# A change to a kernel

A Trainium2 kernel in raw Bass. Each change is traced through the code before it is run; then its result is given, and at the end why.

## The inputs

From the reference program:

~~~python
kernel_name = 'mk_decoder_postln_d1_seqx_r4_260e45'
~~~

The reference program's inputs, by name, type and shape:

~~~text
x: float32 [4, 512, 512]
ctx_1024: float32 [4, 512, 256]
L0_attn_w_qkv: float32 [512, 1536]
L0_attn_w_o: float32 [512, 512]
L0_xattn_Wq: float32 [128, 256]
L0_xattn_bq: float32 [128]
L0_xattn_Wk: float32 [128, 256]
L0_xattn_bk: float32 [128]
L0_ffn_w_gate: float32 [2048, 512]
L0_ffn_w_up: float32 [2048, 512]
L0_ffn_w_down: float32 [512, 2048]
~~~

## The kernel

This version passes the check below. Parts that the changes do not touch are left out, as marked.

~~~python
from contextlib import ExitStack
import numpy as np
import concourse.bass as bass
from concourse import mybir
F32 = mybir.dt.float32
F32R = mybir.dt.float32r
BF16 = mybir.dt.bfloat16
ALU = mybir.AluOpType
ACT = mybir.ActivationFunctionType
AX_X = mybir.AxisListType.X
P = 128
B, T, D = 4, 512, 512
C = 256
H, DH = 16, 32
HG = P // DH
NG = H // HG
TT = T // P
KD = D // P
KC = C // P
FF = 2048
FT = FF // P
NS = FF // 512
LN_EPS = 1e-5
Q_EPS = 1e-5
QB = 128.0
ROUND = float(3 << 22)
# ... lines 27 to 30 left out
CONST = {"ident": (0, 128), "mask_s": (128, 384), "mask_st": (384, 640), "h128": (640, 768), "h16": (768, 896)}
NCONST = 896
# ... lines 33 to 37 left out
def constants():
    c = np.zeros((P, NCONST), np.float32)
    row, col = np.arange(P)[:, None], np.arange(P)[None, :]
    c[:, 0:128] = np.eye(P)
    c[:, 128:256] = np.where(col > row, NEG, 0.0)
    c[:, 256:384] = NEG
    c[:, 384:512] = NEG
    c[:, 512:640] = np.where(col < row, NEG, 0.0)
    c[:, 640:768] = hadamard(P)
    c[:, 768:896] = np.kron(hadamard(FT), np.eye(P // FT))
    return c
class Order:
    def __init__(self, names):
        self.names = list(names)
        self.place = {n: i + 1 for i, n in enumerate(self.names)}
        assert len(self.place) == len(self.names)
        self.n = len(self.names)
    def after(self, name, turn=0, primed=0):
        return turn * self.n + (self.place[name] + primed)
def wait_apart(eng, semaphore, value, passed):
    eng.wait_ge(semaphore, value)
    eng.sem_inc(passed, 1)
def prepare_weights(nc, io, const, w, scratch):
    with ExitStack() as ctx:
        def sb(name, shape, dt):
# ... lines 63 to 135 stand in the diff
            def link(ins):
                links[0] += 1
                ins.then_inc(chain, 1)
                dve.wait_ge(chain, links[0])
            dve.memset(ones[:], 1.0).then_inc(consts_ready, 1)
            dve.memset(const["ones32"][:], 1.0)
            dve.wait_ge(small_loaded, 80)
# ... lines 143 to 184 stand in the diff
            ident = const["f32"][:, a:b]
            pe.wait_ge(small_loaded, 80)
            for i in range(2):
                for c in range(KC):
                    ins = pe.transpose(xw_ps[:, (i * KC + c) * P:(i * KC + c + 1) * P],
# ... lines 190 to 200 stand in the diff
                    for j in range(8):
                        if name == "down":
# ... lines 203 to 209 stand in the diff
W0, W1, M0, M1, S0, S1, OB, DB = range(8)
def attention_items():
    work = []
    turns = {}
    def bank_in(ring):
        turns[ring] = turns.get(ring, -1) + 1
# ... lines 216 to 230 left out
    for i in range(2):
        work.extend(item("proj", 0, i))
# ... lines 233 to 298 left out
def attention(nc, io, const, w, scratch):
    steps = attention_items()
    items = [(n, b) for n, b, k, parts in steps if k == parts - 1]
    banks = [Order(n for n, b in items if b == k) for k in range(6)]
    bank_of = {n: b for n, b in items if b is not None}
# ... lines 304 to 306 left out
    with ExitStack() as ctx:
        def sb(name, shape, dt):
            return ctx.enter_context(nc.sbuf_tensor(name, shape, dt))
        def sem(name):
            return ctx.enter_context(nc.semaphore(name))
        x_sb = sb("x_sb", [P, TT, D], F32)
        ctx_sb = sb("ctx_sb", [P, TT, C], F32)
        xT = [sb(f"xT_{h}", [P, KD, T], F32R) for h in ("hi", "lo")]
# ... lines 315 to 319 left out
        aT = [sb(f"aT_{h}", [P, TT, T], F32R) for h in ("hi", "lo")]
# ... lines 321 to 335 left out
        full = [sem(f"full{k}") for k in range(6)]
        emptied = [sem(f"emptied{k}") for k in range(6)]
        hi_ready = sem("hi_ready")
# ... lines 339 to 359 left out
        block = ctx.enter_context(nc.Block())
        def wait_full(eng, b, name):
            k = bank_of[name]
            eng.wait_ge(full[k], banks[k].after(name, b))
        def wait_emptied(eng, b, *names):
            for name in names:
                k = bank_of[name]
                eng.wait_ge(emptied[k], banks[k].after(name, b, primed=1))
        @block.sync
        def _(sp):
            def load_stacks(b, g):
                for i in range(2):
                    at = bank_of[("proj", g, i)]
                    wait_apart(sp, emptied[at], banks[at].after(("proj", g, i), b, primed=1), passed)
                if g >= 2:
                    last = ("st", g - 2, HG - 1, 2)
                    wait_apart(sp, full[bank_of[last]], banks[bank_of[last]].after(last, b), passed)
                halves_of_both = stage[:].rearrange("p i h t -> p (i h) t")
                for j in range(HG):
                    for place, pair in enumerate((slice(0, 3, 2), slice(0, 4, 3), slice(1, 3))):
                        sp.dma_start(stack[DH * place:DH * (place + 1), g % 2, :, j, :].bitcast(F32),
                                     halves_of_both[DH * j:DH * (j + 1), pair, :].bitcast(F32)).then_inc(stacks_loaded[g % 2], 16)
            def load_ctx(b):
# ... lines 383 to 390 stand in the diff
                        load_stacks(b, name[1] + 2)
                    if name == ("av_end", 0) and more:
                        k = bank_of[("ctxT", KC - 1)]
                        wait_apart(sp, full[k], banks[k].after(("ctxT", KC - 1), b), passed)
                        load_ctx(b + 1)
                    if name[0] == "xnorm":
                        t = name[1]
                        wait_apart(sp, x2_ready, tiles.after(t, b), passed)
                        sp.dma_start(scratch["x2"][bass.ds(b * TT + t, 1), :, :].rearrange("o p d -> (o p) d"),
                                     out_sb[:, t, :]).then_inc(x2_stored[t], 16)
                    if name[0] == "xadd" and more:
                        t = name[1]
                        k = bank_of[("xm", t)]
                        wait_apart(sp, emptied[k], banks[k].after(("xm", t), b, primed=1), passed)
# ... lines 405 to 408 left out
            with sp.Fori(0, B - 1) as b:
                body(b, True)
            body(B - 1, False)
            for t in range(TT):
                sp.wait_ge(x2_stored[t], 16 * B)
        @block.gpsimd
        def _(pool):
# ... lines 416 to 418 left out
            with pool.Fori(0, B) as b:
                for n in range(2 * TT):
                    t = n % TT
                    pool.wait_ge(var_ready, b * (2 * TT) + (n + 1))
                    pool.tensor_tensor(rstd[:, t:t + 1], moments[:, t, 1:2], eps[:], ALU.add).then_inc(eps_added, 1)
# ... lines 424 to 426 left out
        def _(act):
            with act.Fori(0, B) as b:
                for name, bank in items:
# ... lines 430 to 433 left out
                    if kind == "ctxT":
                        act.copy(ctxT[0][:, name[1], :], src[:, :]).then_inc(hi_ready, 1)
                    if kind == "xproj":
                        i = name[1]
                        act.activation(xqk[i][0], src[:, :], ACT.Identity, bias=w["bias"][:, i:i + 1]).then_inc(hi_ready, 1)
                    if kind == "xT":
                        act.copy(xT[0][:, name[1], :], src[:, :]).then_inc(hi_ready, 1)
                    if kind == "proj_out":
                        g, i = name[1:]
                        wait_full(act, b, ("proj", g, i))
                        if g and i == 0:
                            act.wait_ge(stacks_loaded[(g - 1) % 2], b * (2 * N_STACK) + ((g - 1) // 2 + 1) * N_STACK)
                        act.copy(stage[:, i, 0, :], ps[bank_of[("proj", g, i)]][:, :]).then_inc(hi_ready, 1)
                    if kind == "mt":
                        act.copy(stack[96:96 + HG, name[1] % 2, 0, 0, :], src[96:96 + HG, :]).then_inc(hi_ready, 1)
                    if kind == "aT":
                        act.copy(aT[0][:, name[1], :], src[:, :]).then_inc(hi_ready, 1)
                    if kind == "x1T":
                        t = name[1]
                        act.copy(xT[0][:, :, t * P:(t + 1) * P],
                                 src[:, :].rearrange("p (c l) -> p c l", c=KD)).then_inc(hi_ready, 1)
                    if kind == "o_out":
                        act.wait_ge(o_ready, b * NG + (name[1] + 2))
                        act.copy(oT[:, 0, name[1], :], o_f32[:]).then_inc(hi_ready, 1)
                    if kind == "v":
                        t = name[1]
                        wait_full(act, b, name)
                        act.copy(v_sb[:, t, :], src[:, :]).then_inc(emptied[bank], 1)
                    if kind == "energy":
                        t = name[1]
                        act.wait_ge(x_max_ready, energies.after(name, b))
                        act.activation(e_sb[:, t // 2, t % 2, :], src[:, :], ACT.Exp, bias=x_neg_max[:, t:t + 1],
                                       accum_out=x_sum[:, t:t + 1]).then_inc(emptied[bank], 1)
                    if kind == "st":
# ... lines 468 to 473 left out
                        act.activation(p_sb[:, u % 2, j, 0:n], src[:, 0:n], ACT.Exp, scale=SCALE).then_inc(emptied[bank], 1)
        @block.vector
        def _(dve):
            dve.memset(stack[96:128, :, 0, :, :].bitcast(F32), 0.0).then_inc(stack_ones, 1)
            a, _ = CONST["ident"]
            for j in range(HG):
                dve.tensor_copy(stack[96:128, :, 1, j, :],
                                const["f32"][96:128, a + 96 + j:a + 97 + j].to_broadcast([32, 2, T])).then_inc(stack_ones, 1)
            for k in range(6):
                dve.sem_inc(emptied[k], 1)
            dve.sem_inc(o_ready, 1)
            with dve.Fori(0, B) as b:
                links = [0]
                def link(ins):
                    links[0] += 1
                    ins.then_inc(chain, 1)
                    dve.wait_ge(chain, b * CHAIN + links[0])
                def lower(out, src, name):
                    dve.wait_ge(hi_ready, halves.after(name, b))
                    return dve.tensor_tensor(out[0], src, out[1], ALU.subtract)
                def row_moments(t, value):
                    links[0] += 1
                    dve.bn_stats(stats[:, t, :], value).then_inc(chain, 1)
# ... lines 497 to 501 left out
                for name, bank in items:
# ... lines 503 to 508 left out
                    if kind == "xproj":
                        i = name[1]
                        dve.wait_ge(hi_ready, halves.after(name, b))
                        done = dve.scalar_tensor_tensor(out=xqk[i][1], in0=src[:, :], scalar=w["bias"][:, i:i + 1],
                                                        in1=xqk[i][0], op0=ALU.add, op1=ALU.subtract)
# ... lines 514 to 516 left out
                    if kind == "proj_out":
                        g, i = name[1:]
                        at = bank_of[("proj", g, i)]
                        lower((stage[:, i, 1, :], stage[:, i, 0, :]), ps[at][:, :], name).then_inc(emptied[at], 1)
                    if kind == "mt":
                        dve.wait_ge(hi_ready, halves.after(name, b))
# ... lines 523 to 544 left out
                    if kind == "ms":
                        g, j, a = name[1:]
                        wait_full(dve, b, name)
                        if a == 0:
                            out, value = neg_max[:, 0:2, j], src[:, :].rearrange("p (t k) -> p t k", t=2)
                        else:
                            out, value = neg_max[:, a + 1, j:j + 1], src[:, 0:(384, 512)[a - 1]]
# ... lines 552 to 560 left out
                    if kind == "add":
                        t = name[1]
                        wait_full(dve, b, ("wo", t))
                        at = bank_of[("wo", t)]
# ... lines 565 to 570 left out
                    if kind == "xadd":
                        t = name[1]
                        wait_full(dve, b, ("xm", t))
                        at = bank_of[("xm", t)]
                        dve.tensor_tensor(out_sb[:, t, :], ps[at][:, :], x_sb[:, t, :], ALU.add).then_inc(emptied[at], 1)
# ... lines 576 to 582 left out
        def _(pe):
# ... lines 584 to 587 left out
            with pe.Fori(0, B) as b:
# ... lines 589 to 594 left out
                for name, bank, part, parts in steps:
                    kind = name[0]
                    out = ps[bank] if bank is not None else None
                    if bank is not None and part == 0:
                        pe.wait_ge(emptied[bank], banks[bank].after(name, b))
# ... lines 600 to 606 left out
                    if kind == "xproj":
                        i = name[1]
                        wait_emptied(pe, b, ("ctxT", KC - 2), ("ctxT", KC - 1))
                        for c in range(KC):
                            cols = slice((i * KC + c) * P, (i * KC + c + 1) * P)
# ... lines 612 to 628 left out
                    if kind == "proj":
                        g, i = name[1:]
                        cols = slice(i * D + g * P, i * D + (g + 1) * P)
                        wait_emptied(pe, b, ("xT", KD - 2), ("xT", KD - 1))
                        terms = [(c, l, r) for c in range(KD) for l, r in ((0, 1), (1, 0), (0, 0))]
                        each = len(terms) // parts
# ... lines 635 to 638 left out
                    if kind == "v":
                        t = name[1]
                        wait_emptied(pe, b, ("xT", KD - 2), ("xT", KD - 1))
# ... lines 642 to 644 left out
                    if kind == "ms":
# ... lines 646 to 649 left out
                        for t in ((0, 1), (2,), (3,))[a]:
                            n = max(256, (t + 1) * P)
                            at = 256 * t if a == 0 else 0
                            pe.matmul(out[:, at:at + n], q[:, t * P:(t + 1) * P], k[:, 0:n], start=True, stop=False)
                            lo, m = (0, 256) if t == 0 else (at + t * P, P)
# ... lines 655 to 660 left out
                    if kind == "st":
                        g, j, a = name[1:]
                        if a == 0 and j == 0:
                            pe.wait_ge(hi_ready, halves.after(("mt", g), b))
                            wait_emptied(pe, b, ("mt", g))
                        q, k = stack[:, g % 2, 0, j, :], stack[:, g % 2, 1, j, :]
                        for kt in ((0,), (1,), (2, 3))[a]:
                            n = (512, 384, 256, 256)[kt]
                            at = 256 if kt == 3 else 0
# ... lines 670 to 672 left out
                    if kind == "av":
# ... lines 674 to 676 left out
                        if u == 0:
                            pe.wait_ge(o_ready, b * NG + (g + 1))
                        wait_emptied(pe, b, ("st", g, HG - 2, u), ("st", g, HG - 1, u))
                        for kt in ((0,), (1,), (2, 3))[u]:
                            lo = 384 if kt == 3 else 0
# ... lines 682 to 689 left out
                    if kind == "wo":
                        t = name[1]
                        g = part
                        pe.wait_ge(o_lo_ready, b * NG + (g + 1))
                        ins = three_terms(out[:, :], [oT[:, h, g, t * P:(t + 1) * P] for h in range(2)],
                                          [w["o_hi"][:, g, :], w["o_lo"][:, g, :]], g == 0, g == NG - 1)
                    if kind == "x1T":
                        t = name[1]
                        pe.wait_ge(x1_ready, tiles.after(t, b))
                        for c in range(KD):
# ... lines 700 to 705 left out
                                              [h[:, c, :] for h in aT], c == 0, c == TT - 1)
                    if ins is not None and part == parts - 1:
                        ins.then_inc(full[bank], 1)
def feed_forward(nc, io, const, w, scratch):
    with ExitStack() as ctx:
        def sb(name, shape, dt):
# ... lines 712 to 720 stand in the diff
        x2qT = sb("x2qT", [P, KD, P], BF16)
        gated = sb("gated", [P, 2, 512], F32)
        inner = sb("inner", [P, 2, 512], F32)
        innerT = sb("innerT", [P, 2, 512], F32)
        y1 = sb("y1", [P, 2, FF], F32)
        y1T = sb("y1T", [P, 2, 512], F32)
        y2 = sb("y2", [P, 2, FF], F32)
        y2q = sb("y2q", [P, FF], BF16)
        y2qT = sb("y2qT", [P, FF], BF16)
        amax = sb("amax", [P, 2, 8], F32)
        row = sb("row", [P, 4, 8], F32)
        row2 = sb("row2", [P, 4, 8], F32)
        r_sb = sb("r_sb", [P, D], F32)
        out_sb = sb("ff_out", [P, 2, D], F32)
# ... lines 735 to 738 left out
        eps = sb("ff_eps", [P, 1], F32)
        gu_ps = [ctx.enter_context(nc.psum_tensor(f"gu_ps{k}", [P, 2, 512], F32)) for k in range(2)]
        t1_ps = ctx.enter_context(nc.psum_tensor("t1_ps", [P, 512], F32))
        h1_ps = ctx.enter_context(nc.psum_tensor("h1_ps", [P, 512], F32))
        t2_ps = ctx.enter_context(nc.psum_tensor("t2_ps", [P, 512], F32))
        h2_ps = ctx.enter_context(nc.psum_tensor("h2_ps", [P, 512], F32))
# ... lines 745 to 751 stand in the diff
        gu_full = sem("gu_full")
        gate_read = sem("gate_read")
        inner_ready = sem("inner_ready")
        t1_full, t1_free = sem("t1_full"), sem("t1_free")
        h1_full, h1_free = sem("h1_full"), sem("h1_free")
        t2_full, t2_free = sem("t2_full"), sem("t2_free")
# ... lines 758 to 773 left out
        N_QX = 7
        N_QY = 8
        out_rows = io["out"].rearrange("b (t p) d -> (b t) p d", p=P)
# ... lines 777 to 784 left out
                body(pair * 2 + 2, 0, True, True, True, True, True)
            for i in range(NTILES - 1, NTILES + LAG):
                lone(i)
        def after(per, tile, n=0):
            return tile * per + (n + 1)
        block = ctx.enter_context(nc.Block())
# ... lines 791 to 800 stand in the diff
                    wait_apart(sp, out_ready, i + (t + 1), passed)
                    sp.dma_start(out_rows[bass.ds(i + t, 1), :, :].rearrange("o p d -> (o p) d"),
                                 out_sb[:, t, :]).then_inc(out_stored[t], 16)
            for t in range(2):
                sp.wait_ge(out_stored[t], 16 + 16 * NTILES // 2)
        @block.gpsimd
        def _(pool):
# ... lines 808 to 810 left out
            with pool.Fori(0, NTILES) as i:
                pool.wait_ge(var_ready, i + 1)
                pool.tensor_tensor(rstd[:], moments[:, 1:2], eps[:], ALU.add).then_inc(eps_added, 1)
# ... lines 814 to 816 left out
        def _(act):
            def copy_x2qT(tile):
                act.wait_ge(xT_full, after(1, tile))
                act.copy(x2qT[:].rearrange("p c n -> p (c n)"), x2qT_ps).then_inc(xT_free, 1)
            def copy_t1(tile, n):
                act.wait_ge(t1_full, after(NS, tile, n))
                act.copy(innerT[:, n % 2, :], t1_ps[:, :]).then_inc(t1_free, 1)
            def copy_t2(tile, n):
                act.wait_ge(t2_full, after(NS, tile, n))
                act.copy(y1T[:, n % 2, :], t2_ps[:, :]).then_inc(t2_free, 1)
            def copy_y2qT(tile, n):
                act.wait_ge(y2qT_full, after(2, tile, n))
                act.copy(y2qT[:, n * 1024:(n + 1) * 1024], y2qT_ps).then_inc(y2qT_free, 1)
            def body(i, k, has_next, has_0, has_1, has_2, has_3):
                o = 1 - k
                def copy_h2(tile, half, n, older):
# ... lines 833 to 835 left out
                    act.copy(y2[:, half, n * 512:(n + 1) * 512], h2_ps[:, :]).then_inc(h2_free, 1)
                def silu(n):
                    act.wait_ge(gu_full, after(NS, i, n))
                    act.wait_ge(inner_ready, i * NS + (n + 1))
                    act.activation(gated[:, n % 2, :], gu_ps[n % 2][:, 0, :], ACT.Silu,
                                   scale=row[:, k, 3:4]).then_inc(gate_read, 1)
# ... lines 842 to 881 left out
        def _(dve):
            dve.sem_inc(inner_ready, 2)
            for t in range(2):
                dve.sem_inc(out_stored[t], 16)
            def quantise_x2(i, k, first):
                c = lambda n: row[:, k, n:n + 1]
                x = x2[:, bass.ds(i, 1), :].rearrange("p o d -> p (o d)")
                at = i * N_QX
                step = [0]
                def link(ins):
                    step[0] += 1
                    ins.then_inc(x_chain, 1)
                    dve.wait_ge(x_chain, at + step[0])
# ... lines 895 to 904 left out
                dve.tensor_scalar(x2q[:], x2q_f[:], -ROUND, QB - 1.0, ALU.add, ALU.min).then_inc(x2q_ready, 1)
                assert step[0] == N_QX
            def body(i, k, has_next, has_0, has_1, has_2, has_3):
                o = 1 - k
                def inner_product(n):
# ... lines 910 to 914 left out
                    dve.tensor_tensor(inner[:, n % 2, :], gu_ps[n % 2][:, 1, :], gated[:, n % 2, :],
                                      ALU.mult).then_inc(inner_ready, 1)
# ... lines 917 to 920 left out
                def maximum(tile, half, n):
                    dve.wait_ge(h2_free, after(NS, tile, n))
                    dve.tensor_reduce(amax[:, half, n:n + 1], y2[:, half, n * 512:(n + 1) * 512], AX_X, ALU.max,
                                      apply_absolute_value=True).then_inc(y2_max, 1)
                step = [0]
                def link(ins):
                    step[0] += 1
                    ins.then_inc(y_chain, 1)
                    dve.wait_ge(y_chain, (i - 2) * N_QY + step[0])
                if has_0:
                    inner_product(0)
                if has_1:
                    dve.tensor_copy(row2[:, o, 4:5], row[:, o, 4:5]).then_inc(factor_kept, 1)
# ... lines 934 to 937 left out
                if has_3:
                    dve.wait_ge(down_full, after(1, i - 3))
                    dve.scalar_tensor_tensor(out=r_sb[:], in0=down_ps[:, :], scalar=row2[:, o, 2:3],
                                             in1=x2[:, bass.ds(i - 3, 1), :].rearrange("p o d -> p (o d)"),
                                             op0=ALU.mult, op1=ALU.add).then_inc(down_free, 1)
# ... lines 943 to 956 left out
                if has_3:
                    dve.wait_ge(out_stored[o], (i - 3 - o) * 8 + 16)
                    dve.wait_ge(rstd_ready, after(1, i - 3))
                    dve.tensor_scalar(out_sb[:, o, :], r_sb[:], moments[:, 0:1], rstd[:], ALU.subtract,
                                      ALU.mult).then_inc(out_ready, 1)
# ... lines 962 to 976 left out
                if has_2:
                    if has_3:
                        dve.wait_ge(y2qT_full, after(2, i - 3, 1))
                    dve.tensor_scalar(y2q[:], y2[:, k, :], -ROUND, QB - 1.0, ALU.add, ALU.min).then_inc(y2q_ready, 1)
# ... lines 981 to 993 left out
        def _(pe):
# ... lines 995 to 1008 left out
            def body(i, k, has_next, has_0, has_1, has_2, has_3):
# ... lines 1010 to 1036 left out
                def turn_y1(tile, half, n, first=False):
# ... lines 1038 to 1043 left out
                    for j in range(4):
                        jb = 4 * n + j
                        ins = pe.transpose(t2_ps[:, j * P:(j + 1) * P], y1[:, half, jb * P:(jb + 1) * P], ident)
                    ins.then_inc(t2_full, 1)
                def transform_16(tile, n, first=False):
                    pe.wait_ge(t2_free, after(NS, tile, n))
                    if n == 2 and has_3:
# ... lines 1051 to 1057 left out
                def turn_y2q(tile, n):
# ... lines 1059 to 1062 left out
                        pe.wait_ge(y2qT_free, after(2, tile, 0))
                    for j in range(8):
                        cols = slice((8 * n + j) * P, (8 * n + j + 1) * P)
                        ins = pe.transpose(y2qT_ps[:, j * P:(j + 1) * P], y2q[:, cols], ident_b)
                    ins.then_inc(y2qT_full, 1)
                def down(tile):
# ... lines 1069 to 1081 stand in the diff
                    transform_128(i - 1, 2)
                    turn_inner(i - 1, 3)
                if has_3:
                    down(i - 3)
                if has_2:
                    turn_y1(i - 2, k, 2)
                if has_0:
                    gate_up(1)
                if has_2:
# ... lines 1091 to 1096 left out
                if has_2:
# ... lines 1098 to 1100 left out
                if has_1:
                    turn_y1(i - 1, o, 0, not has_2)
# ... lines 1103 to 1105 left out
                if has_1:
                    transform_16(i - 1, 0, not has_2)
# ... lines 1108 to 1112 left out
                    turn_y1(i - 1, o, 1)
                if has_0:
                    transform_128(i, 1)
                    turn_inner(i, 2)
                if has_1:
# ... lines 1118 to 1124 stand in the diff
    with ExitStack() as ctx:
        def sb(name, shape, dt):
            return ctx.enter_context(nc.sbuf_tensor(name, shape, dt))
        const = {"f32": sb("const_f32", [P, NCONST], F32), "ident_b": sb("ident_b", [P, P], BF16),
                 "mask_s": sb("mask_s", [P, 256], BF16), "mask_st": sb("mask_st", [P, 256], BF16),
                 "ones32": sb("ones32", [P, DH], F32)}
        w = {"inv": sb("w_inv", [P, 4], F32), "scale": sb("w_scale", [P, 4], F32), "bias": sb("bias", [P, 2], F32)}
        scratch = {"gate": nc.dram_tensor("gate_ternary", (P, KD * FF), BF16).ap(),
                   "up": nc.dram_tensor("up_ternary", (P, KD * FF), BF16).ap(),
                   "down": nc.dram_tensor("down_ternary", (P, FT * D), BF16).ap(),
                   "x2": nc.dram_tensor("x2_rows", (NTILES, P, D), F32).ap()}
        with ExitStack() as inner:
            for name, shape in (("qkv", [P, KD, 3 * D]), ("o", [P, KD, D]), ("x", [P, 2 * C])):
# ... lines 1138 to 1145 stand in the diff
def kernel(**inputs):
    import numpy as _np
    import concourse.bacc as _bacc
    from concourse import mybir as _mybir
    from concourse.bass_utils import run_bass_kernel_spmd as _run
    nc = _bacc.Bacc("TRN2", target_bir_lowering=False, num_devices=1)
    arrays, io = {}, {}
    for name, short in zip(_INS, _SHORT):
        a = _np.ascontiguousarray(inputs[name])
        arrays[f"in_{name}"] = a
        io[short] = nc.dram_tensor(f"in_{name}", a.shape, _mybir.dt.from_np(a.dtype), kind="ExternalInput").ap()
    arrays["in_constants"] = constants()
    io["consts"] = nc.dram_tensor("in_constants", (P, NCONST), F32, kind="ExternalInput").ap()
    io["out"] = nc.dram_tensor("out_0", (B, T, D), F32, kind="ExternalOutput").ap()
    decoder_layer(nc, io)
    r = _run(nc, [arrays], core_ids=[0])
    return r.results[0]["out_0"]
~~~

## The check

Each version is built for the chip and then run in the instruction-level simulator with its race detector on. The run must end, and the outputs must be finite and agree with the reference within bounds. A version can fail by a data race, a semaphore race, a deadlock, NaN or inf, wrong values, a read of memory that it has not written, or a refusal by the build. The simulator fills memory that was never written with NaN and refuses most reads of bytes that still belong to an earlier tile. The race detector takes semaphore waits and drains, with what follows from them, as order. Queue order serves between TensorE's matmuls and transposes, except in the row-tile case below; on another engine it does not order a compute instruction's write after an earlier compute instruction's read, whatever the distance. It also counts as data races, when nothing orders them, two engines on one PSUM bank and 32-partition quadrant, reads included; two matmuls from different row tiles of one tiling mode into one bank and quadrant; and two Pool instructions in which different Q7 cores both read or both write the same 16 partitions, the cores being counted from each operand's start partition. A wait on an engine's compute instruction covers its earlier compute instructions. Most reads of SBUF or PSUM bytes last written under another tensor's name are refused, padding included.

## Change 1, to the kernel above

~~~diff
--- before.py
+++ after.py
@@ -63,73 +63,111 @@
             return ctx.enter_context(nc.sbuf_tensor(name, shape, dt))
         def sem(name):
             return ctx.enter_context(nc.semaphore(name))
-        raw = [sb(f"raw{i}", [P, 8192], F32) for i in range(2)]
+        raw = [sb(f"raw{i}", [P, 8192], F32) for i in range(3)]
         ternary = sb("ternary", [P, 8192], BF16)
-        turned = [sb(f"turned{i}", [P, 8192], BF16) for i in range(2)]
+        turned = sb("turned", [P, 8192], BF16)
         xw_raw = sb("xw_raw", [P, 2, C], F32)
-        abs_sum = sb("abs_sum", [P, 4], F32)
-        mean = sb("mean", [P, 4], F32)
+        absolute = sb("absolute", [P, 2048], BF16)
+        abs_sum = sb("abs_sum", [P, 3, 4], F32)
+        mean = sb("mean", [P, 3, 4], F32)
         ones = sb("ones", [P, P], F32)
         turn_ps = [ctx.enter_context(nc.psum_tensor(f"turn_ps{i}", [P, 1024], BF16)) for i in range(4)]
         sum_ps = ctx.enter_context(nc.psum_tensor("sum_ps", [P, 512], F32))
         xw_ps = ctx.enter_context(nc.psum_tensor("xw_ps", [P, 512], F32))
         small_loaded = sem("small_loaded")
-        weight_loaded = [sem(f"weight_loaded{i}") for i in range(4)]
+        weight_loaded = [[sem(f"weight_loaded{i}_{q}") for q in range(4)] for i in range(4)]
         consts_ready = sem("consts_ready")
         summed = sem("summed")
         total_ready = sem("total_ready")
         chain = sem("weights_chain")
+        raw_used = sem("raw_used")
         ternary_ready = sem("ternary_ready")
         turned_full = sem("turned_full")
         turned_copied = sem("turned_copied")
-        turned_stored = [sem(f"turned_stored{i}") for i in range(3)]
+        turned_stored = [sem(f"turned_stored{i}") for i in range(2)]
         xw_turned = sem("xw_turned")
         hi_ready = sem("w_hi_ready")
-        lo_ready = sem("w_lo_ready")
-        ffn = [("gate", 0, 0), ("up", 0, 2), ("down", 1, 3)]
+        names = ("gate", "up", "down")
+        N = len(names)
         NB = 8
+        HB = NB // 2
+        quarter = lambda q: slice(2048 * q, 2048 * (q + 1))
+        def turned_cols(name, m):
+            if name == "down":
+                return slice(m * 1024, (m + 1) * 1024)
+            at = (m % HB) * FF + (m // HB) * 1024
+            return slice(at, at + 1024)
         block = ctx.enter_context(nc.Block())
         @block.sync
         def _(sp):
             sp.dma_start(const["f32"][:], io["consts"]).then_inc(small_loaded, 16)
-            sp.dma_start(xw_raw[:, 0, :], io["Wq"]).then_inc(small_loaded, 16)
-            sp.dma_start(xw_raw[:, 1, :], io["Wk"]).then_inc(small_loaded, 16)
-            sp.dma_start(w["bias"][:, 0:1], io["bq"].rearrange("(p o) -> p o", o=1)).then_inc(small_loaded, 16)
-            sp.dma_start(w["bias"][:, 1:2], io["bk"].rearrange("(p o) -> p o", o=1)).then_inc(small_loaded, 16)
-            sp.dma_start(raw[0][:, :].rearrange("p (r h) -> p r h", h=D),
-                         io["gate"].rearrange("(r p) h -> p r h", p=P)).then_inc(weight_loaded[0], 16)
-            sp.dma_start(raw[1][:, 0:KD * 3 * D].rearrange("p (c n) -> p c n", n=3 * D),
-                         io["w_qkv"].rearrange("(c p) n -> p c n", p=P)).then_inc(weight_loaded[1], 16)
-            sp.dma_start(raw[1][:, KD * 3 * D:].rearrange("p (c n) -> p c n", n=D),
-                         io["w_o"].rearrange("(c p) n -> p c n", p=P)).then_inc(weight_loaded[1], 16)
-            sp.wait_ge(ternary_ready, 1)
-            sp.dma_start(raw[0][:, :].rearrange("p (r h) -> p r h", h=D),
-                         io["up"].rearrange("(r p) h -> p r h", p=P)).then_inc(weight_loaded[2], 16)
-            sp.wait_ge(lo_ready, 1)
-            sp.dma_start(raw[1][:, :].rearrange("p (r i) -> p r i", i=FF),
-                         io["down"].rearrange("(r p) i -> p r i", p=P)).then_inc(weight_loaded[3], 16)
-            for k, (name, _, _) in enumerate(ffn):
-                sp.wait_ge(turned_copied, NB * (k + 1))
-                sp.dma_start(scratch[name], turned[k % 2][:]).then_inc(turned_stored[k], 16)
-            for k in range(len(ffn)):
-                sp.wait_ge(turned_stored[k], 16)
+            for k, name in enumerate(names):
+                for q in range(4):
+                    rows = io[name].rearrange("(r p) h -> p r h", p=P)
+                    each = rows.shape[1] // 4
+                    sp.dma_start(raw[k][:, quarter(q)].rearrange("p (r h) -> p r h", r=each),
+                                 rows[:, each * q:each * (q + 1), :]).then_inc(weight_loaded[k][q], 16)
+                if k == 0:
+                    sp.dma_start(xw_raw[:, 0, :], io["Wq"]).then_inc(small_loaded, 16)
+                    sp.dma_start(xw_raw[:, 1, :], io["Wk"]).then_inc(small_loaded, 16)
+                    sp.dma_start(w["bias"][:, 0:1], io["bq"].rearrange("(p o) -> p o", o=1)).then_inc(small_loaded, 16)
+                    sp.dma_start(w["bias"][:, 1:2], io["bk"].rearrange("(p o) -> p o", o=1)).then_inc(small_loaded, 16)
+            sp.wait_ge(raw_used, 1)
+            for c in range(KD):
+                sp.dma_start(raw[0][:, quarter(c)][:, 0:3 * D], io["w_qkv"][c * P:(c + 1) * P, :]).then_inc(weight_loaded[3][c], 16)
+                sp.dma_start(raw[0][:, quarter(c)][:, 3 * D:], io["w_o"][c * P:(c + 1) * P, :]).then_inc(weight_loaded[3][c], 16)
+            for k, name in enumerate(names):
+                for half in range(2):
+                    sp.wait_ge(turned_copied, NB * k + HB * (half + 1))
+                    if name == "down":
+                        cols = slice(half * 4096, (half + 1) * 4096)
+                        out, value = scratch[name][:, cols], turned[:, cols]
+                    else:
+                        out, value = [t.rearrange("p (c h n) -> p c h n", c=KD, h=2)[:, :, half, :] for t in (scratch[name], turned[:])]
+                    sp.dma_start(out, value).then_inc(turned_stored[half], 16)
+            for half in range(2):
+                sp.wait_ge(turned_stored[half], 16 * N)
         @block.scalar
         def _(act):
-            act.wait_ge(weight_loaded[0], 16)
-            act.activation(turned[0][:], raw[0][:], ACT.Abs, accum_out=abs_sum[:, 0:1]).then_inc(summed, 1)
-            act.wait_ge(weight_loaded[1], 32)
-            act.copy(w["qkv_hi"][:].rearrange("p c n -> p (c n)"), raw[1][:, 0:KD * 3 * D])
-            act.copy(w["o_hi"][:].rearrange("p c n -> p (c n)"), raw[1][:, KD * 3 * D:]).then_inc(hi_ready, 1)
+            def absolute_sums(k, q):
+                act.wait_ge(weight_loaded[k][q], 16)
+                if k or q:
+                    act.wait_ge(summed, 4 * k + q)
+                act.activation(absolute[:], raw[k][:, quarter(q)],
+                               ACT.Abs, accum_out=abs_sum[:, k, q:q + 1]).then_inc(summed, 1)
+            def copy_turned(k, half):
+                if k:
+                    act.wait_ge(turned_stored[half], 16 * k)
+                for n in range(HB):
+                    m = HB * half + n
+                    act.wait_ge(turned_full, NB * k + m + 1)
+                    act.copy(turned[:, turned_cols(names[k], m)], turn_ps[m % 4][:, :]).then_inc(turned_copied, 1)
+            def high_halves(c):
+                act.wait_ge(weight_loaded[3][c], 32)
+                act.copy(w["qkv_hi"][:, c, :], raw[0][:, quarter(c)][:, 0:3 * D])
+                act.copy(w["o_hi"][:, c, :], raw[0][:, quarter(c)][:, 3 * D:]).then_inc(hi_ready, 1)
+            for q in range(4):
+                absolute_sums(0, q)
             act.wait_ge(xw_turned, 1)
             act.copy(w["x_hi"][:], xw_ps[:, :]).then_inc(hi_ready, 1)
-            for k in range(len(ffn)):
-                if k >= 2:
-                    act.wait_ge(turned_stored[k - 2], 16)
-                for n in range(NB):
-                    act.wait_ge(turned_full, NB * k + n + 1)
-                    if k == 0 and n == 0:
-                        act.wait_ge(summed, 1)
-                    act.copy(turned[k % 2][:, n * 1024:(n + 1) * 1024], turn_ps[n % 4][:, :]).then_inc(turned_copied, 1)
+            absolute_sums(1, 0)
+            absolute_sums(1, 1)
+            copy_turned(0, 0)
+            absolute_sums(1, 2)
+            absolute_sums(1, 3)
+            copy_turned(0, 1)
+            absolute_sums(2, 0)
+            absolute_sums(2, 1)
+            copy_turned(1, 0)
+            absolute_sums(2, 2)
+            absolute_sums(2, 3)
+            copy_turned(1, 1)
+            high_halves(0)
+            high_halves(1)
+            copy_turned(2, 0)
+            high_halves(2)
+            high_halves(3)
+            copy_turned(2, 1)
         @block.vector
         def _(dve):
             links = [0]
@@ -143,42 +181,45 @@
             for name, dst in (("ident", "ident_b"), ("mask_s", "mask_s"), ("mask_st", "mask_st")):
                 a, b = CONST[name]
                 dve.tensor_copy(const[dst][:], const["f32"][:, a:b]).then_inc(consts_ready, 1)
-            def scale_of(k, n):
+            def scale_of(k):
                 dve.wait_ge(total_ready, k + 1)
-                link(dve.tensor_scalar(mean[:, k:k + 1], sum_ps[:, k:k + 1], 1.0 / n, Q_EPS, ALU.mult, ALU.max))
-                link(dve.reciprocal(w["scale"][:, k:k + 1], mean[:, k:k + 1]))
+                m = mean[:, k, 0:1]
+                link(dve.tensor_reduce(m, sum_ps[:, 4 * k:4 * k + 4], AX_X, ALU.add))
+                link(dve.tensor_scalar(m, m, 1.0 / (FF * D), Q_EPS, ALU.mult, ALU.max))
+                link(dve.reciprocal(w["scale"][:, k:k + 1], m))
                 link(dve.reciprocal(w["inv"][:, k:k + 1], w["scale"][:, k:k + 1]))
-            def make_ternary(k, buf):
-                link(dve.tensor_scalar(raw[buf][:], raw[buf][:], w["scale"][:, k:k + 1], ROUND, ALU.mult, ALU.add))
-                if k:
-                    dve.wait_ge(turned_full, NB * k)
-                if k == 2:
-                    for r in range(KD):
-                        cols = slice(r * FF, (r + 1) * FF)
-                        ins = dve.tensor_scalar(ternary[:, cols].rearrange("p (b t j) -> p t b j", t=FT, j=8),
-                                                raw[buf][:, cols].rearrange("p (t b j) -> p t b j", t=FT, j=8),
-                                                -ROUND, 1.0, ALU.add, ALU.min)
-                    link(ins)
-                else:
-                    link(dve.tensor_scalar(ternary[:], raw[buf][:], -ROUND, 1.0, ALU.add, ALU.min))
-                dve.tensor_scalar(ternary[:], ternary[:], -1.0, None, ALU.max).then_inc(ternary_ready, 1)
-            scale_of(0, FF * D)
-            make_ternary(0, 0)
+            def make_ternary(k):
+                link(dve.tensor_scalar(raw[k][:], raw[k][:], w["scale"][:, k:k + 1], ROUND, ALU.mult, ALU.add))
+                for half in range(2):
+                    cols = slice(half * 4096, (half + 1) * 4096)
+                    if k:
+                        dve.wait_ge(turned_full, NB * k if names[k] == "down" else NB * (k - 1) + HB * (half + 1))
+                    if names[k] == "down":
+                        NJ = P // 8
+                        some = slice(half * NJ // 2, (half + 1) * NJ // 2)
+                        for r in range(KD):
+                            row = slice(r * FF, (r + 1) * FF)
+                            ins = dve.tensor_scalar(ternary[:, row].rearrange("p (b t j) -> p t b j", t=FT, j=8)[:, :, some, :],
+                                                    raw[k][:, row].rearrange("p (t b j) -> p t b j", t=FT, j=8)[:, :, some, :],
+                                                    -ROUND, 1.0, ALU.add, ALU.min)
+                        link(ins)
+                        part = ternary[:].rearrange("p (r h n) -> p r h n", r=KD, h=2)[:, :, half, :]
+                    else:
+                        part = ternary[:, cols]
+                        ins = dve.tensor_scalar(part, raw[k][:, cols], -ROUND, 1.0, ALU.add, ALU.min)
+                        link(ins)
+                    dve.tensor_scalar(part, part, -1.0, None, ALU.max).then_inc(ternary_ready, 1)
+                if k == 0:
+                    dve.sem_inc(raw_used, 1)
+            for k in range(N):
+                scale_of(k)
+                make_ternary(k)
             dve.wait_ge(hi_ready, 1)
-            dve.tensor_tensor(w["qkv_lo"][:].rearrange("p c n -> p (c n)"), raw[1][:, 0:KD * 3 * D],
-                              w["qkv_hi"][:].rearrange("p c n -> p (c n)"), ALU.subtract)
-            dve.tensor_tensor(w["o_lo"][:].rearrange("p c n -> p (c n)"), raw[1][:, KD * 3 * D:],
-                              w["o_hi"][:].rearrange("p c n -> p (c n)"), ALU.subtract).then_inc(lo_ready, 1)
-            dve.wait_ge(hi_ready, 2)
             dve.tensor_tensor(w["x_lo"][:], xw_ps[:, :], w["x_hi"][:], ALU.subtract)
-            for k, (name, buf, load) in enumerate(ffn):
-                if k == 0:
-                    continue
-                dve.wait_ge(weight_loaded[load], 16)
-                dve.tensor_reduce(abs_sum[:, k:k + 1], raw[buf][:], AX_X, ALU.add,
-                                  apply_absolute_value=True).then_inc(summed, 1)
-                scale_of(k, FF * D)
-                make_ternary(k, buf)
+            for c in range(KD):
+                dve.wait_ge(hi_ready, c + 2)
+                dve.tensor_tensor(w["qkv_lo"][:, c, :], raw[0][:, quarter(c)][:, 0:3 * D], w["qkv_hi"][:, c, :], ALU.subtract)
+                dve.tensor_tensor(w["o_lo"][:, c, :], raw[0][:, quarter(c)][:, 3 * D:], w["o_hi"][:, c, :], ALU.subtract)
         @block.tensor
         def _(pe):
             a, b = CONST["ident"]
@@ -190,11 +231,12 @@
                                        xw_raw[:, i, c * P:(c + 1) * P], ident)
             ins.then_inc(xw_turned, 1)
             pe.wait_ge(consts_ready, 4)
-            for k, (name, _, _) in enumerate(ffn):
-                pe.wait_ge(summed, k + 1)
-                pe.matmul(sum_ps[:, k:k + 1], ones[:], abs_sum[:, k:k + 1], start=True, stop=True).then_inc(total_ready, 1)
-                pe.wait_ge(ternary_ready, k + 1)
+            for k, name in enumerate(names):
+                pe.wait_ge(summed, 4 * (k + 1))
+                pe.matmul(sum_ps[:, 4 * k:4 * k + 4], ones[:], abs_sum[:, k, :], start=True, stop=True).then_inc(total_ready, 1)
                 for n in range(NB):
+                    if n % HB == 0:
+                        pe.wait_ge(ternary_ready, 2 * k + n // HB + 1)
                     m = NB * k + n
                     if m >= 4:
                         pe.wait_ge(turned_copied, m - 3)
@@ -203,7 +245,7 @@
                             jb, r = 2 * n + j // 4, j % 4
                             src = ternary[:, r * FF + jb * P:r * FF + (jb + 1) * P]
                         else:
-                            c, r = n // 2, 8 * (n % 2) + j
+                            c, r = n % HB, 8 * (n // HB) + j
                             src = ternary[:, r * D + c * P:r * D + (c + 1) * P]
                         ins = pe.transpose(turn_ps[n % 4][:, j * P:(j + 1) * P], src, const["ident_b"][:])
                     ins.then_inc(turned_full, 1)
@@ -383,8 +425,18 @@
                 sp.dma_start(ctx_sb[:], io["ctx"][bass.ds(b, 1), :, :].rearrange("o (t p) c -> p (o t) c", p=P)).then_inc(ctx_loaded, 16)
             def load_x(b, t):
                 sp.dma_start(x_sb[:, t, :], io["x"][bass.ds(b, 1), t * P:(t + 1) * P, :].rearrange("o p d -> (o p) d")).then_inc(x_loaded, 16)
+            def load_ffn_weights(b):
+                for i in range(2):
+                    k = bank_of[("proj", NG - 1, i)]
+                    sp.wait_ge(full[k], banks[k].after(("proj", NG - 1, i), b))
+                for name in ("gate", "up"):
+                    sp.dma_start(w["ffn"][name], scratch[name]).then_inc(w["ffn_loaded"], 16)
+                for half in range(2):
+                    sp.dma_start(w["ffn"]["down"][half], scratch["down"][:, half * 4096:(half + 1) * 4096]).then_inc(w["ffn_loaded"], 16)
             def body(b, more):
                 for name, _ in items:
+                    if name == ("av_end", 1) and not more:
+                        load_ffn_weights(b)
                     if name[0] == "proj_out" and name[2] == 1 and name[1] < 2:
                         load_stacks(b, name[1])
                     if name[0] == "av_end" and name[1] + 2 < NG:
@@ -712,9 +764,8 @@
             return ctx.enter_context(nc.sbuf_tensor(name, shape, dt))
         def sem(name):
             return ctx.enter_context(nc.semaphore(name))
-        gate_w = sb("gate_w", [P, KD, FF], BF16)
-        up_w = sb("up_w", [P, KD, FF], BF16)
-        down_w = sb("down_w", [P, FT, D], BF16)
+        gate_w, up_w = [w["ffn"][name].rearrange("p (c n) -> p c n", c=KD) for name in ("gate", "up")]
+        down_w = [half.rearrange("p (t n) -> p t n", t=FT // 2) for half in w["ffn"]["down"]]
         x2 = sb("x2", [P, NTILES, D], F32)
         x2q_f = sb("x2q_f", [P, D], F32)
         x2q = sb("x2q", [P, D], BF16)
@@ -745,7 +796,6 @@
         x2qT_ps = t1_ps[:, 0:256].bitcast(BF16)
         y2qT_ps = t2_ps[:, :].bitcast(BF16)
         down_ps = h2_ps
-        ffn_loaded = [sem(f"ffn_loaded{k}") for k in range(2)]
         x2_loaded = [sem(f"x2_loaded{k}") for k in range(2)]
         x2q_ready = sem("x2q_ready")
         xT_full, xT_free = sem("xT_full"), sem("xT_free")
@@ -791,10 +841,7 @@
         @block.sync
         def _(sp):
             sp.dma_start(x2[:, 0:1, :], scratch["x2"][0:1].rearrange("n p d -> p n d")).then_inc(x2_loaded[0], 16)
-            sp.dma_start(gate_w[:].rearrange("p c n -> p (c n)"), scratch["gate"]).then_inc(ffn_loaded[0], 16)
-            sp.dma_start(up_w[:].rearrange("p c n -> p (c n)"), scratch["up"]).then_inc(ffn_loaded[0], 16)
             sp.dma_start(x2[:, 1:, :], scratch["x2"][1:].rearrange("n p d -> p n d")).then_inc(x2_loaded[1], 16)
-            sp.dma_start(down_w[:].rearrange("p c n -> p (c n)"), scratch["down"]).then_inc(ffn_loaded[1], 16)
             with sp.Fori(0, NTILES // 2) as pair:
                 i = pair * 2
                 for t in range(2):
@@ -1069,13 +1116,11 @@
                     pe.wait_ge(y2qT_free, after(2, tile, 1))
                     pe.wait_ge(h2_free, after(NS, tile + 1, 1) if has_2 else after(NS, tile, NS - 1))
                     for n in range(FT):
-                        ins = pe.matmul(down_ps[:, :], y2qT[:, n * P:(n + 1) * P], down_w[:, n, :],
+                        ins = pe.matmul(down_ps[:, :], y2qT[:, n * P:(n + 1) * P], down_w[n // 8][:, n % 8, :],
                                         start=(n == 0), stop=(n == FT - 1))
                     ins.then_inc(down_full, 1)
                 if has_0:
                     gate_up(0)
-                if has_2 and not has_3:
-                    pe.wait_ge(ffn_loaded[1], 16)
                 if has_3:
                     turn_y2q(i - 3, 1)
                 if has_1:
@@ -1118,7 +1163,7 @@
                     transform_16(i - 1, 1)
                 if has_2:
                     turn_y2q(i - 2, 0)
-            pe.wait_ge(ffn_loaded[0], 32)
+            pe.wait_ge(w["ffn_loaded"], 64)
             turn_x2q(0, False)
             passes(pe, body)
 def decoder_layer(nc, io):
@@ -1138,8 +1183,11 @@
                 for half in ("hi", "lo"):
                     w[f"{name}_{half}"] = inner.enter_context(nc.sbuf_tensor(f"w_{name}_{half}", shape, F32R))
             prepare_weights(nc, io, const, w, scratch)
+            place = [w[f"qkv_{half}"][:].rearrange("p c n -> p (c n)").bitcast(BF16) for half in ("hi", "lo")]
+            w["ffn"] = {"gate": place[0][:, 0:8192], "up": place[1][:, 0:8192], "down": [h[:, 8192:12288] for h in place]}
+            w["ffn_loaded"] = inner.enter_context(nc.semaphore("ffn_loaded"))
             attention(nc, io, const, w, scratch)
-        feed_forward(nc, io, const, w, scratch)
+            feed_forward(nc, io, const, w, scratch)
 _INS = ["x", "ctx_1024", "L0_attn_w_qkv", "L0_attn_w_o", "L0_xattn_Wq", "L0_xattn_bq", "L0_xattn_Wk", "L0_xattn_bk",
         "L0_ffn_w_gate", "L0_ffn_w_up", "L0_ffn_w_down"]
 _SHORT = ["x", "ctx", "w_qkv", "w_o", "Wq", "bq", "Wk", "bk", "gate", "up", "down"]
~~~

### Trace

1. Hunks in order.
   - Prepare buffers: `raw` goes from 2 to 3, `turned` from two buffers to one; `absolute`, `abs_sum` [P,3,4] and `mean` [P,3,4] are new or reshaped. `weight_loaded` becomes 4x4, `raw_used` is new, `turned_stored` is indexed by half.
   - SP: quarter loads, a reload of `raw[0]` with w_qkv/w_o, and stores by half.
   - ACT: absolute sums, turned copies and high halves interleaved.
   - DVE: scale from four columns, ternary by half, low halves last.
   - PE: 4-column sum, waits by half, new c/r mapping.
   - Attention SP: `load_ffn_weights` in the last batch.
   - Feed-forward: weights are views of `w["qkv_hi"/"lo"]`; `ffn_loaded` is one semaphore waited at 64; `down_w` is a list of two; `feed_forward` moves inside `inner`.

2. Space in bytes per partition during preparation.
   - raw 3*32768 = 98304; ternary 16384; turned 16384; xw_raw 2048; absolute 4096; abs_sum 48; mean 48; ones 512. Sum 137824.
   - Constants: 3584+256+512+512+128 = 4992, plus 16+16+8 = 5032.
   - qkv 2*24576, o 2*8192, x 2*2048 = 69632.
   - Total 212488. The Trainium skill's SBUF page gives 224 KiB less 16 KiB of scratch, about 208 KiB. That leaves a few hundred bytes, and rounding the small tensors up to 32 adds 88. It fits, narrowly.
   - Feed-forward holds about 75 KB of weights and constants plus roughly 100 KB of its own. No problem there.

3. Loads. Gate rows are [P,16,512], `each` = 4, and 4*512 = 2048, one quarter. Down is [P,4,2048], `each` = 1, also 2048. `small_loaded` gets 16 + 4*16 = 80, as waited. `weight_loaded[3][c]` gets two DMAs and is waited at 32, its full count. Shapes and counts agree.

4. Is `raw[0]` reloaded while still read? `dve.sem_inc(raw_used, 1)` is a sequencer operation and waits for nothing in flight. The last DVE read of `raw[0]` is the half-1 `tensor_scalar(part, raw[k][:, cols], ...)`, and `link(ins)` waits on `chain` after it. The remaining op touches only `ternary`. ACT's reads precede through `summed` 4, the PE matmul, and `total_ready` 1. The reload is ordered.

5. Sums. ACT waits `summed >= 4k+q` before overwriting `absolute`; calls go (0,0..3), (1,0), (1,1), (1,2) and so on, so values match. PE waits 4, 8, 12 and writes `sum_ps` columns 4k..4k+3. Could that collide with DVE's read of the previous columns? PE issues matmul k+1 after gating on `ternary_ready` 2k+2, which follows DVE's reduce. Each group is one matmul with start, so cleared bits lose nothing. The in-place `mean` ops are each linked.

6. Ternary by half. Gate half 0 is columns 0..4095, r = 0..7; PE n = 0..3 reads r = 8*0+j. Half 1 is r = 8..15 for n = 4..7. For up, DVE waits `turned_full` 4 then 8, matching those reads. Down's halves cut differently (columns 0..1023 of every r), so the code waits `NB * k` = 16 for both. PE waits 2k + n//4 + 1: for down n=0 gives 5, n=4 gives 6. Down n=0..3 reads jb 0..7, columns below 1024 of each r. `ternary` is safe.

7. The same change of layout occurs in `turned`. Is it guarded too? For gate and up, `turned_cols` gives (m%4)*2048 + (m//4)*1024: half 0 writes 0..1023, 2048..3071, 4096..5119, 6144..7167; half 1 writes 1024..2047, 3072..4095 and so on. SP stores the same sets via `"p (c h n) -> p c h n"`. Down writes m*1024, so its half 0 covers 0..4095 contiguously.
   - Gate to up (k=1): half 0 waits `turned_stored[0]` 16 and half 1 waits `turned_stored[1]` 16, the same columns each time. Ordered.
   - Up to down, `copy_turned(2, 0)`: the wait is `turned_stored[0] >= 32`, meaning gate and up half 0 have landed. m=0 writes 0..1023, covered. m=1 writes 1024..2047, which belong to up's half 1. That store increments `turned_stored[1]` from 16 to 32. ACT's latest wait on it is 16, in `copy_turned(1, 1)`, satisfied by gate.

8. Does another path order up's half-1 store before that ACT copy?
   - SP issues the store after `turned_copied` 16, then waits `turned_copied` 20. Completion reaches only `turned_stored[1]`.
   - Printed waiters on it are ACT's `copy_turned(k, 1)` and SP's final `16 * N`. `copy_turned(2, 1)`, waiting 32, comes later than m=1.
   - `high_halves(0)` and `(1)` wait on `weight_loaded[3]`, DMAs issued before all stores.
   - `turned_full` 18 comes from PE, which waits `turned_copied` and `ternary_ready`; DVE waits `turned_full`, `total_ready` and `chain`. None observes a store.
   - The wait for up's half-0 store gives no order either; SP issues that store before the half-1 store.
   The DMA reading `turned[:, 1024:2048]` and the ACT write there are unordered. m=3 hits 3072..4095 likewise.

9. Deadlock before that? ACT runs sums 0, x_hi, two sums, copy(0,0), two sums, copy(0,1). PE gate n=7 needs `turned_copied` 4; up's matmul needs `summed` 8, given before copy(0,1). `high_halves` needs `raw_used`, raised after gate's ternary. Every chain advances.

10. Low halves: x_hi raises `hi_ready` to 1, each c raises it to c+2; DVE waits exactly so. The o_hi increment covers the qkv_hi copy ahead of it.

11. Attention reload. qkv holds 24576 bytes = 12288 bf16: 8192 plus 4096 for half of down. SP waits for both `("proj", 3, i)` fulls at b=3. The `v` matmuls also read qkv; whether they precede proj 3 lies in left-out lines 233 to 298, so this is not judged. The views keep the tensor's name. Four DMAs give 64, as PE waits. `down_w[n // 8][:, n % 8, :]` matches 16 blocks.

12. Weighing. The space sum is tight but fits. The missing order on `turned` between up's half-1 store and down's copy m=1 exists on every schedule, because no wait carries it, and it arises in preparation ahead of anything in attention. The forecast is a data race reported by the detector.

Verdict before the run: it fails with a data race (chance of passing: 4 in 100).

### Result

The version failed with a data race.

~~~text
RaceCondition: Single-core race (core 0)
WRITE(turned) without proper synchronization with prior op READ(turned) that updates turned_stored1 to 32, but this WRITE only waited on turned_stored1 >= 16. The prior op is SDMA packets on HWDGE queue of SP (qSPDynamicHW) engines 0,1,2,3,4,5,6,7,8,9,10,11,12,13,14,15 (#28 on engine 0).
Prior Instruction I-85 :  SP DMACopy wait:S[turned_copied]>=16 out=[dt.bfloat16@up_ternary_set+1024:[[2048, 512], [1, 1], [1, 1024]]] in=[dt.bfloat16@turned_set+1024:[[8192, 128], [2048, 4], [1, 1024]]] queue=qSPDynamicHW mode=Copy oob_is_err=True cce_op=AluOpType.bypass single_packet=False ant_dge_precooked=False  update:S[turned_stored1]+=16
Current Instruction I-175 : ACT TensorCopy wait:S[turned_full]>=18 out=[dt.bfloat16@turned_set+1024:[[8192, 128], [1, 1024]]] in=[dt.bfloat16@turn_ps1_set:[[1024, 128], [1, 1024]]]  update:S[turned_copied]++1
~~~

## Trying a fix

Trace steps 7 and 8 found this fault. I-85 is up's half-1 store, which raises `turned_stored1` to 32. I-175, waiting `turned_full` 18, is down's m=1 copy over `turned` columns 1024..2047. ACT's latest wait there, `>= 16`, comes from `copy_turned(1, 1)`.

~~~diff
--- before.py
+++ after.py
@@ -139,4 +139,6 @@
                 if k:
                     act.wait_ge(turned_stored[half], 16 * k)
+                if names[k] == "down" and half == 0:
+                    act.wait_ge(turned_stored[1], 16 * k)
                 for n in range(HB):
                     m = HB * half + n
~~~

Before down's first copy, ACT now holds both stores of up at 32, so all of `turned` is free. No deadlock follows: the awaited store needs only `turned_copied` 16, which `copy_turned(1, 1)` already gave. Down's own stores need 20 and 24, so their increments come after the new wait. No count or buffer changes. The main risk is a hidden fault in the attention reload, whose order against the `v` matmuls rests on left-out lines. Chance of passing: 85 in 100.

The patched version passed the check.

The pass confirms that the added wait closes the gap and brings no deadlock; the patched version was not run on a chip. It cures the fault. It gives up a little overlap: m=0 writes columns 0..1023, which of up's two stores only the half-0 store reads, so the new wait could also stand between m=0 and m=1. The forecast's risk, the attention reload against the `v` matmuls, did not show in the check.

## Why change 1 failed

The deciding rule, in the Trainium skill's DMA page, is that only the full completion count shows that a transfer is done, and here ACT had not waited for that of up's half-1 store, whose bytes it overwrites. Before the change `turned` had two whole buffers: down reused gate's after `turned_stored[k - 2]` at 16, which covered every column. A chip would be exposed too, since nothing held ACT until the store had read; up's ternary weights could be corrupted (not run).

The trace in hindsight. The forecast was right, with the right cause. Step 7 decided it, by listing the columns of each half in both layouts; step 8 closed the other paths. The recount of step 2 gives 137824 + 5032 + 69632 = 212488 bytes, a few hundred under about 208 KiB. Step 11 left open, on left-out lines, whether the `v` matmuls end before `load_ffn_weights`; the patched version keeps that reload, so the simulator's check is met there. The pass also bears out the fit of step 2 and the absence of deadlock in step 9.

To carry over. When one buffer is reused in halves with a semaphore per half, list the columns each half covers for every user; where the split differs between users, a half's wait may not cover all that it overwrites.
